# A change to a kernel

A Trainium2 kernel in raw Bass. Each change is traced through the code before it is run; then its result is given, and at the end why.

## The inputs

The reference program's inputs, by name, type and shape:

~~~text
x: float32 [16, 128, 512]
ctx_512: float32 [16, 128, 128]
L0_xattn_Wq: float32 [512, 512]
L0_xattn_Wkv_expand: float32 [1024, 128]
L0_xattn_Wout: float32 [512, 512]
L0_ffn_Wg: float32 [8, 512]
L0_ffn_W1: float32 [8, 256, 512]
L0_ffn_W2: float32 [8, 512, 256]
L0_ffn_W3: float32 [8, 256, 512]
L0_ffn_bias: float32 [8]
L1_ffn_gate_w: float32 [2816, 512]
L1_ffn_down_w: float32 [512, 1408]
L1_ffn_gate_norm_w: float32 [512]
L1_ffn_down_norm_w: float32 [1408]
~~~

## The kernel

This version passes the check below. Parts that the changes do not touch are left out, as marked.

~~~python
from contextlib import ExitStack
import concourse.bass as bass
from concourse import mybir
P = 128
ALU = mybir.AluOpType
ACT = mybir.ActivationFunctionType
AX = mybir.AxisListType
F32 = mybir.dt.float32
BF16 = mybir.dt.bfloat16
I32 = mybir.dt.int32
U32 = mybir.dt.uint32
B = 16
H = 512
HC = H // P
L = 128
EPS = 1e-5
NH0, HD0 = 16, 32
E, FF = 8, 256
FC = FF // P
QH, KVH, HD1 = 32, 8, 16
GROUP = QH // KVH
INTER = 1408
IC = INTER // P
GATE_TILES = 2 * INTER // P
SLOT_TILES = (2 * B * P + E * (P - 1)) // P + 1
SLOT_TILES += SLOT_TILES % 2
SLOTS = SLOT_TILES * P
REGION = B * P + P
ZERO_ROW = E * REGION
NEG = -3.0e38
BIG = 3.0e38
ROUND = 12582912.0
GATE_ABS = GATE_TILES * H // B
DOWN_ABS = HC * INTER // B
CHUNKS = [(0, 512), (512, 512), (1024, 384)]
HG = 4
def need(eng, sem, value, alone=False):
    if isinstance(value, int) and value <= 0:
        return
    eng.wait_ge(sem, value)
    if alone and not isinstance(value, int):
        eng.nop(nofuse=True)
def at(t, i, *rest):
    if isinstance(i, int):
        return t[(slice(None), i) + rest]
    ap = t[(slice(None), bass.ds(i, 1)) + rest]
    n = len(ap.shape)
    names = " ".join("abcdef"[k] for k in range(n - 2))
    return ap.rearrange(f"p o {names} -> p (o a) {names[2:]}" if n > 2 else "p o -> p o")
def bodies(eng, count, body, head=1, tail=1):
    for b in range(2 * head):
        body(b, b % 2, b // 2)
    with eng.Fori(head, count // 2 - tail) as j:
        for p in range(2):
            body(j * 2 + p, p, j)
    for b in range(count - 2 * tail, count):
        body(b, b % 2, b // 2)
class Steps:
    def __init__(self, eng, sem, per=0, alone=False):
        self.eng, self.sem, self.per, self.alone, self.first, self.base, self.n = eng, sem, per, alone, 0, 0, 0
    def loop(self, per):
        self.first, self.per, self.alone = self.n, per, True
    def body(self, b):
        self.base, self.n = b * self.per + self.first, 0
    def mark(self, ins):
        ins.then_inc(self.sem, 1)
        self.n += 1
        return self.base + self.n
    def then(self, ins):
        need(self.eng, self.sem, self.mark(ins), self.alone)
    def end(self):
        rest = self.per - self.n
        assert rest >= 0, (self.n, self.per)
        if rest:
            self.eng.drain().then_inc(self.sem, rest)
        self.n = self.per
        self.eng.wait_ge(self.sem, self.base + self.n)
def decoder_kernel(nc, x, ctx, Wq, Wkv, Wout, Wg, W1, W2, W3, bias, gate_w, down_w, gnorm, dnorm, out):
    slots_in = nc.dram_tensor("slots_in", [ZERO_ROW + P, H], F32, kind="Internal").ap()
    slots_out = nc.dram_tensor("slots_out", [SLOTS, H], F32, kind="Internal").ap()
    with ExitStack() as stack:
        def sb(name, shape, dt=F32):
            return stack.enter_context(nc.sbuf_tensor(name, shape, dt))
        def sem(name):
            return stack.enter_context(nc.semaphore(name))
        m = {}
        m["X"] = sb("X", [P, B, H])
        m["CTX"] = sb("CTX", [P, B, L])
        m["ident"] = sb("ident", [P, P])
        m["identb"] = sb("identb", [P, P], BF16)
        m["absum"] = sb("absum", [P, 2, B])
        m["ones"] = sb("ones", [P, P])
        m["half"] = sb("half", [P, 1])
        m["pos"] = sb("pos", [P, 2, B], U32)
        m["wt"] = sb("wt", [P, 2, B])
# ... lines 96 to 99 left out
        with ExitStack() as moe:
            m["first"] = []
            m["sem"] = lambda name: m["first"].append(moe.enter_context(nc.semaphore(name))) or m["first"][-1]
            m["W13T"] = moe.enter_context(nc.sbuf_tensor("W13T", [P, E, HC, 2 * FF], F32))
            m["W2T"] = moe.enter_context(nc.sbuf_tensor("W2T", [P, E, FC, H], F32))
            for name, shape, dt in (
                    ("prob", [P, B, E], F32),
                    ("pick", [P, 2, B, E], F32),
                    ("row_in", [P, 2, B], F32),
                    ("cum", [P, E], BF16),
                    ("tri", [P, P], BF16), ("onesb", [P, P], BF16),
                    ("iota", [P, SLOT_TILES], F32), ("ebase", [P, E], F32)):
                m[name] = moe.enter_context(nc.sbuf_tensor(name, shape, dt))
            layer0_attention(nc, m, x, ctx, Wq, Wkv, Wout, Wg, W1, W2, W3, bias, gate_w, down_w, slots_in)
            m["sem"] = sem
            experts(nc, m, gate_w, down_w, slots_in, slots_out)
        layer1(nc, m, slots_out, gnorm, dnorm, out)
def layer0_attention(nc, m, x, ctx, Wq, Wkv, Wout, Wg, W1, W2, W3, bias, gate_w, down_w, slots_in):
    X, CTX, ident, identb = m["X"], m["CTX"], m["ident"], m["identb"]
# ... lines 119 to 121 left out
    NB = B + 4
    RANK = 64
    with ExitStack() as stack:
        def sb(name, shape, dt=F32):
            return stack.enter_context(nc.sbuf_tensor("a_" + name, shape, dt))
        def sem(name):
            return m["sem"]("a_" + name)
# ... lines 129 to 137 left out
        pre = W13T[:, 0:2, :, :].rearrange("p e c n -> p (e c) n")
        prekv = W13T[:, 2, 0:2, :].rearrange("p c (t n) -> p (c t) n", n=P)
# ... lines 140 to 142 left out
        xn = sb("xn", [P, H])
        xn2 = sb("xn2", [P, 2, H])
        brow = sb("brow", [P, E])
        order = sb("order", [P, E])
        ex = sb("ex", [P, E])
        rk = sb("rk", [P, E])
        pr = sb("pr", [P, E])
        score = sb("score", [P, E])
        mark = sb("mark", [P, E])
        best = sb("best", [P, 1])
        pk = sb("pk", [P, 2, E])
        both = sb("both", [P, E], BF16)
        row = sb("row", [P, 2, E])
        rowf = sb("rowf", [P, 2])
        slot = sb("slot", [P, 2, 2], U32)
        xT = sb("xT", [P, HC, P])
        x2T = sb("x2T", [P, HC, P])
        qT = sb("qT", [P, 2, HC, P])
        kT = sb("kT", [P, 2, HC, P])
        V = sb("V", [P, 2, NH0, HD0 + 1])
        mx = sb("mx", [P, 2, HG])
        spare = m["R"][:, 2 * (2 * HC * H + 2 * H):][:, 0:12 * H + 4 * P].bitcast(F32)
        D = spare[:, 0:2 * H].rearrange("p (g h k) -> p g h k", g=2, h=HG)
        PT = spare[:, 2 * H:4 * H].rearrange("p (g h k) -> p g h k", g=2, h=HG)
        On = spare[:, 4 * H:5 * H]
        OT = spare[:, 5 * H:6 * H].rearrange("p (c n) -> p c n", c=HC)
        cx = spare[:, 6 * H:6 * H + P]
        ctxT = spare[:, 6 * H + P:6 * H + 2 * P]
        rden = sb("rden", [P, 2, 8])
        st = sb("st", [P, 2, 6])
        mv1 = sb("mv1", [P, 2])
        rs1 = sb("rs1", [P, 1])
        mv2 = sb("mv2", [P, 2])
        rs2 = sb("rs2", [P, 1])
        S = [bank("S0"), bank("S1")]
        T = [bank("T0"), bank("T1")]
# ... lines 179 to 185 stand in the diff
        pre_t, pre_e = sem("pre_t"), sem("pre_e")
        front = ["xT", "cT", "K", "Q", "V"]
        att = ["T0", "T1", "T2", "T3", "W0", "W1", "W2"]
        tail = ["OT", "x2T"]
        ready = {k: sem("ready_" + k) for k in front + att + tail}
        evac = {k: sem("evac_" + k) for k in front + att + tail}
        s_done, s_max, s_sub, s_exp = sem("s_done"), sem("s_max"), sem("s_sub"), sem("s_exp")
        pv_done, o_done = sem("pv_done"), sem("o_done")
        rstd1_done, rstd2_done = sem("rstd1_done"), sem("rstd2_done")
        stats1, stats2, xn_done, xn2_done = sem("stats1"), sem("stats2"), sem("xn_done"), sem("xn2_done")
        y_done, x2_done, r_done = sem("y_done"), sem("x2_done"), sem("r_done")
        abs_done, cx_done = sem("abs_done"), sem("cx_done")
        ex_done, rank_done, rk_done, both_done, counted, kept, row_done, slot_done = (
            sem(k) for k in ("ex_done", "rank_done", "rk_done", "both_done", "counted", "kept", "row_done",
                             "slot_done"))
        sent = m["sent"]
        dve_steps, pool_steps = sem("dve_steps"), sem("pool_steps")
        def count(kind, b):
            return b + 1 if kind in front else b if kind in att else b - 1
        def routed(b, k):
            return not isinstance(b, int) or 0 <= b - k < B
        def has(kind, b):
            if not isinstance(b, int):
                return True
            return 0 <= count(kind, b) - 1 < B
        ring = {"T": ["T0", "xT", "T1", "OT", "T2", "T3", "x2T"], "F": ["cT", "K", "Q", "W0", "V", "W1", "W2"]}
        where = {k: (r, i) for r, ks in ring.items() for i, k in enumerate(ks)}
        def before(kind, b):
            r, i = where[kind]
            ks, back = ring[r], 2 if r == "T" else 1
            while True:
                i -= back
                if i < 0:
                    i, b = i + len(ks), b - 1
                if has(ks[i], b) or (isinstance(b, int) and b < 0):
                    return ks[i], b
        def tbank(kind, p):
            return T[(p * len(ring["T"]) + where[kind][1]) % 2]
        pre_jobs = [("q", r) for r in range(HC)] + [("kv", r) for r in range(2)] + [("o", r) for r in range(HC)] \
            + [("g", 0)]
        block = stack.enter_context(nc.Block())
# ... lines 227 to 238 stand in the diff
                if has("W0", b):
                    need(sp, ready["W2"], b - 1)
                    rows = slice(e_half * P, (e_half + 1) * P)
                    if isinstance(e, int):
                        w1, w3, w2 = W1[e], W3[e], W2[e]
                    else:
                        w1, w3, w2 = (w[bass.ds(e, 1)].rearrange("o a b -> (o a) b") for w in (W1, W3, W2))
                    sp.dma_start(wn[:, 0, :], w1[rows, :]).then_inc(ld_stage, 16)
                    sp.dma_start(wn[:, 1, :], w3[rows, :]).then_inc(ld_stage, 16)
                    sp.dma_start(wn[:, 2, :].rearrange("p (t n) -> p t n", n=P),
                                 w2[:, rows].rearrange("(t p) n -> p t n", p=P)).then_inc(ld_stage, 16)
                if has("xT", b):
                    need(sp, abs_done, b)
                    gf = gate_w.rearrange("(p a) b -> p (a b)", p=P)
                    df = down_w.rearrange("(p a) b -> p (a b)", p=P)
                    sp.dma_start(absn[:, 0:GATE_ABS], gf[:, bass.ds(b * GATE_ABS, GATE_ABS)]).then_inc(ld_abs, 16)
                    sp.dma_start(absn[:, GATE_ABS:], df[:, bass.ds(b * DOWN_ABS, DOWN_ABS)]).then_inc(ld_abs, 16)
                if isinstance(b, int) and b == 1:
                    sp.wait_ge(zeroed, 1)
                    sp.dma_start(slots_in[ZERO_ROW:ZERO_ROW + P, :], zero).then_inc(filled, 16)
            bodies(sp, NB, body, head=2, tail=3)
            sp.wait_ge(filled, 16)
        @block.gpsimd
        def _(pool):
            step = Steps(pool, pool_steps)
            step.then(pool.memset(ident[:], 0.0))
            pool.affine_select(out=ident[:], in_=ident[:], compare_op=ALU.not_equal, fill=1.0, base=0,
                               pattern=[[-1, P]], channel_multiplier=1).then_inc(consts, 1)
            step.then(pool.memset(mask4[:], 0.0))
            pool.affine_select(out=mask4[:], in_=mask4[:], compare_op=ALU.is_ge, fill=NEG, base=0,
                               pattern=[[0, HG], [-1, P]], channel_multiplier=1).then_inc(consts, 1)
            pool.memset(half[:], -0.5).then_inc(consts, 1)
            pool.memset(V[:, :, :, HD0:HD0 + 1], 1.0).then_inc(consts, 1)
            pool.memset(ones[:], 1.0).then_inc(consts, 1)
            pool.memset(zero, 0.0).then_inc(zeroed, 1)
            pool.wait_ge(consts, 5)
            pool.tensor_copy(identb[:], ident[:]).then_inc(consts, 1)
            pool.memset(onesb[:], 1.0).then_inc(consts, 1)
            pool.memset(cum[:], 0.0).then_inc(consts, 1)
            pool.wait_ge(consts, 8)
            pool.affine_select(out=tri[:], in_=onesb[:], compare_op=ALU.is_ge, fill=0.0, base=-1,
                               pattern=[[1, P]], channel_multiplier=-1).then_inc(consts, 1)
            pool.wait_ge(consts, 9)
            def front(b):
                need(pool, ready["cT"], b, True)
                pool.tensor_copy(cx[:], at(CTX, b)).then_inc(cx_done, 1)
                need(pool, stats1, b + 1, True)
# ... lines 286 to 293 stand in the diff
                if routed(b, 4):
                    need(pool, rk_done, b - 3, True)
                    pool.tensor_tensor(cum[:], cum[:], both[:], ALU.add).then_inc(counted, 1)
                    need(pool, row_done, b - 3, True)
                    need(pool, sent[p], 32 * (j - 2), True)
                    step.then(pool.tensor_copy(slot[:, p, :], rowf[:]))
                    for c in range(2):
                        pool.indirect_dma_start(out=slots_in, out_offset=bass.IndirectOffsetOnAxis(
                            ap=slot[:, p, c:c + 1], axis=0), in_=xn2[:, p, :], in_offset=None).then_inc(sent[p], 16)
                    pool.tensor_copy(m["row_in"][:, :, bass.ds(b - 4, 1)].rearrange("p c o -> p (c o)"), rowf[:]
                                     ).then_inc(slot_done, 1)
                if has("xT", b + 1):
                    front(b + 1)
                if has("OT", b):
                    need(pool, stats2, b - 1, True)
                    need(pool, xn2_done, b - 2, True)
                    step.then(pool.tensor_scalar(rs2[:], mv2[:, 1:2], EPS, None, ALU.add))
                    pool.tensor_tensor(rs2[:], rs2[:], half[:], ALU.pow).then_inc(rstd2_done, 1)
                if routed(b, 3):
                    need(pool, both_done, b - 2, True)
                    pool.tensor_copy(m["pick"][:, :, bass.ds(b - 3, 1), :].rearrange("p c o e -> p c (o e)"), pk[:]
                                     ).then_inc(kept, 1)
                    pool.tensor_copy(at(m["prob"], b - 3), pr[:]).then_inc(kept, 1)
                step.end()
            bodies(pool, NB, body, head=2, tail=3)
            for q in range(2):
                pool.wait_ge(sent[q], 32 * B // 2)
# ... lines 321 to 328 stand in the diff
                if kind == "g":
                    for c in range(HC):
                        last = pe.transpose(bk[:, c * E:(c + 1) * E], preg[:, c * P:(c + 1) * P], ident[0:E, 0:E])
                else:
                    for c in range(4):
                        src = (pre[:, r, c * P:(c + 1) * P] if kind == "q" else prekv[:, 4 * r + c, :] if kind == "kv"
                               else pre[:, HC + r, c * P:(c + 1) * P])
                        last = pe.transpose(bk[:, c * P:(c + 1) * P], src, ident[:])
                last.then_inc(pre_t, 1)
            pe.wait_ge(pre_e, len(pre_jobs))
            def free(kind, b):
                k, bb = before(kind, b)
                need(pe, evac[k], count(k, bb))
            def scores(b, p, g):
                q = 1 - p
                n = 4 * b - 4 + g
                need(pe, s_sub, n - 1)
                if g == 0:
                    pe.wait_ge(evac["Q"], b)
                    pe.wait_ge(evac["K"], b)
                bk, rows = S[g % 2], slice(HD0 * g, HD0 * (g + 1))
                pe.matmul(bk[:], identb[:], mask4[:].rearrange("p a b -> p (a b)"), start=True, stop=False)
                for c in range(HG):
                    last = pe.matmul(bk[:, c * P:(c + 1) * P], qT[rows, q, c, :], kT[rows, q, c, :],
                                     start=False, stop=(c == HG - 1), tile_position=(HD0 * g, 0))
                last.then_inc(s_done, 1)
            def probs_t(b, p, g):
                pe.wait_ge(s_exp, 4 * b - 3 + g)
                free(f"T{g}", b)
                bk = tbank(f"T{g}", p)
                for j in range(HG):
                    last = pe.transpose(bk[:, j * P:(j + 1) * P], D[:, g % 2, j, :], ident[:])
                last.then_inc(ready[f"T{g}"], 1)
            def pv(b, p, g):
                q = 1 - p
                pe.wait_ge(evac[f"T{g}"], b)
                if g == 0:
# ... lines 366 to 459 left out
            bodies(pe, NB, body, head=2, tail=3)
        @block.scalar
        def _(act):
            for n, (kind, r) in enumerate(pre_jobs):
# ... lines 464 to 467 left out
                elif kind == "kv":
# ... lines 469 to 486 left out
            def weights(b, p, j, k):
                e, half_e = j - 1 + p, 1 - p
                if k == 2 and isinstance(b, int) and b == B:
# ... lines 490 to 544 left out
            bodies(act, NB, body, head=2, tail=3)
        @block.vector
        def _(dve):
# ... lines 548 to 552 left out
                dve.tensor_scalar(dst, src, mv[:, 0:1], rs[:], ALU.subtract, ALU.mult).then_inc(signal, 1)
            def softmax_head(b, g):
                n = 4 * b - 4 + g
                dve.wait_ge(s_done, n + 1)
                bk = S[g % 2][:].rearrange("p (h k) -> p h k", h=HG)
                dve.tensor_reduce(mx[:, g % 2, :], bk, AX.X, ALU.max).then_inc(s_max, 1)
                dve.wait_ge(s_max, n + 1)
                if g >= 2:
                    dve.wait_ge(ready[f"T{g - 2}"], b)
                else:
                    need(dve, ready[f"T{g + 2}"], b - 1)
                dve.tensor_tensor(D[:, g % 2], bk, mx[:, g % 2, :, None].broadcast_to([P, HG, P]),
                                  ALU.subtract).then_inc(s_sub, 1)
            def out_half(b, p, k):
                q = 1 - p
                dve.wait_ge(pv_done, 4 * b - 4 + 2 * k + 2)
                bk = O[k][:, 0:8 * (HD0 + 1)].rearrange("p (h d) -> p h d", h=8)
                step.then(dve.reciprocal(rden[:, k, :], bk[:, :, HD0]))
                need(dve, ready["OT"], b - 1)
                four = "p (g c) d -> p g c d"
                rd = rden[:, k, :, None].broadcast_to([P, 8, HD0])
                dve.tensor_tensor(On.rearrange("p (c g d) -> p g c d", g=HG, d=HD0)[:, 2 * k:2 * k + 2],
                                  bk[:, :, 0:HD0].rearrange(four, g=2), rd.rearrange(four, g=2),
                                  ALU.mult).then_inc(o_done, 1)
            def front(b):
                if isinstance(b, int) and b < 2:
                    dve.wait_ge(ld_x[b], 16)
                ln_stats(at(X, b), mv1[:], 0, stats1)
            def front_norm(b):
                need(dve, rstd1_done, b + 1)
                need(dve, ready["xT"], b)
                normalise(xn[:], at(X, b), mv1, rs1, xn_done)
            front(0)
            front_norm(0)
            dve.wait_ge(consts, 9)
            step.then(dve.tensor_tensor_scan(iota[:], ones[:, 0:SLOT_TILES], ones[:, 0:SLOT_TILES], -1.0,
# ... lines 589 to 595 stand in the diff
                step.then(dve.scalar_tensor_tensor(mark[:], score[:], best[:], order[:], ALU.is_ge, ALU.mult))
                step.then(dve.tensor_reduce(best[:], mark[:], AX.X, ALU.max))
                step.then(dve.tensor_scalar(pk[:, c, :], mark[:], best[:], None, ALU.is_equal))
            def body(b, p, j):
                a, f, t, r = has("T0", b), has("xT", b), has("OT", b), routed(b, 3)
                step.body(b)
                if a:
                    softmax_head(b, 2)
                if routed(b, 4):
                    dve.wait_ge(rk_done, b - 3)
                    step.then(dve.tensor_tensor(rk[:], rk[:], ebase[:], ALU.add))
                    step.then(dve.tensor_tensor(row[:], pk[:], rk[:, None, :].broadcast_to([P, 2, E]), ALU.mult))
                    need(dve, slot_done, b - 4)
                    dve.tensor_reduce(rowf[:], row[:], AX.X, ALU.add).then_inc(row_done, 1)
                    dve.wait_ge(row_done, b - 3)
                if has("xT", b + 1):
                    need(dve, xn_done, b + 1)
                    front(b + 1)
                if r:
                    dve.wait_ge(ex_done, b - 2)
                    step.then(dve.tensor_scalar(mark[:], ex[:], 1.0, None, ALU.add))
                    need(dve, kept, 2 * (b - 3))
                    step.then(dve.reciprocal(pr[:], mark[:]))
                    step.then(dve.tensor_tensor(score[:], pr[:], brow[:], ALU.add))
                if a:
                    softmax_head(b, 3)
                if has("xT", b + 1):
                    front_norm(b + 1)
                if r:
                    pick(0)
                    step.then(dve.scalar_tensor_tensor(score[:], pk[:, 0, :], -BIG, score[:], ALU.mult, ALU.add))
                if f:
                    dve.wait_ge(ld_abs, 32 * (b + 1))
                    bb = bass.ds(b, 1)
                    step.mark(dve.tensor_reduce(m["absum"][:, 0, bb], absn[:, 0:GATE_ABS], AX.X, ALU.add,
                                                apply_absolute_value=True))
# ... lines 632 to 657 left out
            bodies(dve, NB, body, head=2, tail=3)
def experts(nc, m, gate_w, down_w, slots_in, slots_out):
# ... lines 660 to 664 left out
    NB = SLOT_TILES + 2
    with ExitStack() as stack:
        def sb(name, shape, dt=F32):
            return stack.enter_context(nc.sbuf_tensor("e_" + name, shape, dt))
        def sem(name):
            return m["sem"]("e_" + name)
        def bank(name, dt=F32):
            return stack.enter_context(nc.psum_tensor("e_" + name, [P, 2048 // mybir.dt.size(dt)], dt))
        tmp = sb("tmp", [P, B, E])
        den = sb("den", [P, B])
        rows = sb("rows", [P, B])
# ... lines 676 to 682 left out
        over = sb("over", [1, SLOT_TILES, E])
        te = sb("te", [1, SLOT_TILES, E])
        who = sb("who", [1, SLOT_TILES])
        first = sb("first", [1, SLOT_TILES])
        start = sb("start", [1, SLOT_TILES], I32)
        which = sb("which", [1, SLOT_TILES], I32)
        asum = sb("asum", [P, 2])
        xg = sb("xg", [P, 2, H])
        y = sb("y", [P, 2, H])
        xT = sb("xT", [P, 2, HC, P])
        sg = sb("sg", [P, FF])
        g = sb("g", [P, 2, FF])
        gT = sb("gT", [P, FC, P])
        wst = sb("wst", [P, 2, H])
        wr = sb("wr", [P, H])
        wq = sb("wq", [P, 2, H], BF16)
        XB = [bank("X0"), bank("X1")]
        GB = bank("G")
        HB = [bank("H0"), bank("H1")]
        YB = [bank("Y0"), bank("Y1")]
        WB = bank("W", BF16)
        s_sum, s_cnt, s_rows, s_table, padded, steps = (
            sem(k) for k in ("sum", "cnt", "rows", "table", "padded", "steps"))
        ld_xg = [sem("ld_xg0"), sem("ld_xg1")]
        ld_wst = [sem("ld_wst0"), sem("ld_wst1")]
        x_t, x_e, h_done, silu_done, g_done, g_t, g_e, y_done, y_e = (
            sem(k) for k in ("x_t", "x_e", "h_done", "silu_done", "g_done", "g_t", "g_e", "y_done", "y_e"))
        stored = [sem("stored0"), sem("stored1")]
        wq_r, wq_m, wq_done, wq_t, wq_e = (sem(k) for k in ("wq_r", "wq_m", "wq_done", "wq_t", "wq_e"))
        def run(eng, body):
            jobs = GATE_TILES + IC
            assert GATE_TILES % 2 == 0 and jobs < SLOT_TILES
            for b in range(4):
                body(b, b % 2, b // 2, "gate")
            with eng.Fori(2, GATE_TILES // 2) as j:
                for p in range(2):
                    body(j * 2 + p, p, j, "gate")
            with eng.Fori(GATE_TILES // 2, jobs // 2) as j:
                for p in range(2):
                    body(j * 2 + p, p, j, "down")
            j = jobs // 2
            if jobs % 2:
                body(2 * j, 0, j, "down")
                body(2 * j + 1, 1, j, None)
                j += 1
            with eng.Fori(j, NB // 2 - 1) as j:
                for p in range(2):
                    body(j * 2 + p, p, j, None)
            for p in range(2):
                body(NB - 2 + p, p, NB // 2 - 1, None)
        def stage(b, k):
            return not isinstance(b, int) or 0 <= b - k < SLOT_TILES
        block = stack.enter_context(nc.Block())
        @block.sync
        def _(sp):
            for s in m["first"]:
                sp.sem_clear(s)
            def body(b, p, j, job):
                if job:
                    need(sp, wq_r, b - 1)
                    if job == "gate":
                        sp.dma_start(wst[:, p, :], gate_w[bass.ds(b * P, P), :]).then_inc(ld_wst[p], 16)
                    else:
                        sp.dma_start(wst[:, p, :].rearrange("p (t n) -> p t n", n=P),
                                     down_w[:, bass.ds((b - GATE_TILES) * P, P)].rearrange("(t p) n -> p t n", p=P)
                                     ).then_inc(ld_wst[p], 16)
# ... lines 749 to 758 stand in the diff
                    sp.dma_start(slots_out[bass.ds((b - 3) * P, P), :], y[:, 1 - p, :]).then_inc(stored[1 - p], 16)
            run(sp, body)
            sp.wait_ge(y_e, SLOT_TILES)
            sp.dma_start(slots_out[(SLOT_TILES - 1) * P:, :], y[:, (SLOT_TILES - 1) % 2, :]
                         ).then_inc(stored[(SLOT_TILES - 1) % 2], 16)
            for p in range(2):
                sp.wait_ge(stored[p], 16 * SLOT_TILES // 2)
        @block.gpsimd
        def _(pool):
            pool.memset(zeros[:], 0.0).then_inc(s_rows, 1)
            pool.wait_ge(s_rows, 2)
            for e in range(E):
                pool.indirect_dma_start(out=slots_in, out_offset=bass.IndirectOffsetOnAxis(
                    ap=idx[:, e:e + 1], axis=0), in_=zeros[:], in_offset=None).then_inc(padded, 16)
            pool.wait_ge(padded, 16 * E)
        @block.tensor
        def _(pe):
            pe.matmul(XB[1][:, 0:E], m["onesb"][:], m["cum"][:], start=True, stop=True).then_inc(s_cnt, 1)
            pe.wait_ge(s_sum, 1)
            pe.matmul(YB[0][:, 0:2], ones[:], asum[:], start=True, stop=True).then_inc(s_cnt, 1)
            pe.wait_ge(s_table, 1)
            def expert(i):
                pe.nop(nofuse=True)
                return pe.value_load(which[0:1, bass.ds(i, 1)], min_val=0, max_val=E - 1)
            def body(b, p, j, job):
                if stage(b, 2):
                    pe.wait_ge(g_done, b - 1)
                    need(pe, g_e, b - 2)
                    for c in range(FC):
                        last = pe.transpose(GB[:, c * P:(c + 1) * P], g[:, p, c * P:(c + 1) * P], ident[:])
                    last.then_inc(g_t, 1)
                if stage(b, 0):
                    pe.wait_ge(ld_xg[p], 16 * (j + 1))
                    need(pe, x_e, b - 1)
                    for c in range(HC):
                        last = pe.transpose(XB[p][:, c * P:(c + 1) * P], xg[:, p, c * P:(c + 1) * P], ident[:])
                    last.then_inc(x_t, 1)
                if stage(b, 1):
                    pe.wait_ge(x_e, b)
                    need(pe, g_done, b - 2)
                    e = expert(b - 1)
                    for c in range(HC):
                        last = pe.matmul(HB[1 - p][:], xT[:, 1 - p, c, :], at(W13T, e, c), start=(c == 0),
                                         stop=(c == HC - 1))
                    last.then_inc(h_done, 1)
                if job:
                    pe.wait_ge(wq_done, b + 1)
                    need(pe, wq_e, b)
                    for c in range(4):
                        last = pe.transpose(WB[:, c * P:(c + 1) * P], wq[:, p, c * P:(c + 1) * P], identb[:])
                    last.then_inc(wq_t, 1)
                if stage(b, 2):
                    pe.wait_ge(g_e, b - 1)
                    need(pe, y_e, b - 2)
                    e = expert(b - 2)
                    for c in range(FC):
                        last = pe.matmul(YB[p][:], gT[:, c, :], at(W2T, e, c), start=(c == 0), stop=(c == FC - 1))
                    last.then_inc(y_done, 1)
            run(pe, body)
        @block.scalar
        def _(act):
            def body(b, p, j, job):
                if stage(b, 2):
                    act.wait_ge(g_t, b - 1)
                    need(act, y_done, b - 2)
                    act.copy(gT[:], GB[:, 0:FF].rearrange("p (c n) -> p c n", c=FC)).then_inc(g_e, 1)
                if stage(b, 0):
                    act.wait_ge(x_t, b + 1)
                    need(act, h_done, b - 1)
                    act.copy(xT[:, p], XB[p][:].rearrange("p (c n) -> p c n", c=HC)).then_inc(x_e, 1)
                if stage(b, 1):
                    act.wait_ge(h_done, b)
                    need(act, g_done, b - 1)
                    act.activation(sg[:], HB[1 - p][:, 0:FF], ACT.Silu).then_inc(silu_done, 1)
                if job:
                    act.wait_ge(wq_t, b + 1)
                    src = WB[:, 0:H]
                    if job == "gate":
                        act.copy(gateT[:, :, bass.ds(b * P, P)], src.rearrange("p (c n) -> p c n", c=HC)).then_inc(wq_e, 1)
                    else:
                        act.copy(at(downT, b - GATE_TILES), src).then_inc(wq_e, 1)
            run(act, body)
        @block.vector
        def _(dve):
# ... lines 843 to 853 left out
            def over_tiles(t):
                return t[0:1, None, :].broadcast_to([1, SLOT_TILES, E])
            then(dve.tensor_tensor(over[:], over_tiles(upto), iota[0:1, :, None].broadcast_to([1, SLOT_TILES, E]),
# ... lines 857 to 859 left out
            dve.tensor_scalar(which[:], who[:], float(E - 1), None, ALU.min).then_inc(s_table, 1)
# ... lines 861 to 872 left out
            for c in range(2):
                then(dve.tensor_tensor(tmp[:], m["pick"][:, c], delta[:, None, :].broadcast_to([P, B, E]), ALU.mult))
# ... lines 875 to 880 left out
            then(dve.tensor_tensor(m["wt"][:], m["wt"][:], den[:, None, :].broadcast_to([P, 2, B]), ALU.mult))
            def body(b, p, j, job):
                if job:
                    k = 0 if job == "gate" else 1
                    dve.wait_ge(ld_wst[p], 16 * (j + 1))
                    need(dve, wq_done, b)
                    dve.tensor_scalar(wr[:], wst[:, p, :], m["wscale"][:, k:k + 1], ROUND, ALU.mult,
                                      ALU.add).then_inc(wq_r, 1)
                    dve.wait_ge(wq_r, b + 1)
                    need(dve, wq_t, b - 1)
                    dve.tensor_scalar(wr[:], wr[:], -ROUND, 1.0, ALU.add, ALU.min).then_inc(wq_m, 1)
                    dve.wait_ge(wq_m, b + 1)
                    dve.tensor_scalar(wq[:, p, :], wr[:], -1.0, None, ALU.max).then_inc(wq_done, 1)
                if stage(b, 1):
                    dve.wait_ge(silu_done, b)
                    need(dve, g_t, b - 2)
                    dve.tensor_tensor(g[:, 1 - p, :], HB[1 - p][:, FF:2 * FF], sg[:], ALU.mult).then_inc(g_done, 1)
                if stage(b, 2):
                    dve.wait_ge(y_done, b - 1)
                    need(dve, stored[p], 16 * (j - 1))
                    dve.tensor_copy(y[:, p, :], YB[p][:]).then_inc(y_e, 1)
            run(dve, body)
def layer1(nc, m, slots_out, gnorm, dnorm, out):
    X, CTX, ident, identb, half = m["X"], m["CTX"], m["ident"], m["identb"], m["half"]
# ... lines 905 to 907 left out
    NB = B + 4
# ... lines 909 to 911 left out
    with ExitStack() as stack:
        def sb(name, shape, dt=F32):
            return stack.enter_context(nc.sbuf_tensor("c_" + name, shape, dt))
        def sem(name):
            return m["sem"]("c_" + name)
# ... lines 917 to 963 left out
        stored = [sem("stored0"), sem("stored1")]
# ... lines 965 to 980 left out
        def stage(b, k):
            return not isinstance(b, int) or 0 <= b - k < B
# ... lines 983 to 994 left out
        def _(sp):
            sp.dma_start(g1[:], gnorm.rearrange("(a n) -> a n", a=1).broadcast_to([P, H])).then_inc(ld_g, 16)
            sp.dma_start(g2[:], dnorm.rearrange("(a n) -> a n", a=1).broadcast_to([P, INTER])).then_inc(ld_g, 16)
            def body(b, p, j):
                if stage(b, 4):
                    sp.wait_ge(out_done, b - 3)
                    sp.dma_start(out[bass.ds(b - 4, 1)].rearrange("o p d -> (o p) d"), xo[:, p, :]
                                 ).then_inc(stored[p], 16)
            bodies(sp, NB, body, head=2, tail=3)
            for p in range(2):
                sp.wait_ge(stored[p], 16 * B // 2)
        @block.gpsimd
        def _(pool):
            step = Steps(pool, pool_steps, alone=True)
            def gather(b, p):
                need(pool, x3_done, b - 1, True)
                pool.tensor_copy(slot[:, p, :], m["pos"][:, :, bass.ds(b, 1)].rearrange("p c o -> p (c o)")
                                 ).then_inc(slot_set, 1)
                need(pool, slot_set, b + 1, True)
                for c in range(2):
                    pool.indirect_dma_start(out=yg[:, p, c, :], out_offset=None, in_=slots_out,
                                            in_offset=bass.IndirectOffsetOnAxis(
                                                ap=slot[:, p, c:c + 1], axis=0)).then_inc(gathered[p], 16)
            def residual(b, k):
                need(pool, o_done, 2 * b - 1 + k, True)
                xb = X[:, b - 1, k * 256:(k + 1) * 256] if isinstance(b, int) else (
                    X[:, bass.ds(b - 1, 1), k * 256:(k + 1) * 256].rearrange("p o n -> p (o n)"))
# ... lines 1022 to 1045 left out
            def body(b, p, j):
                f, a, u, d, e = (stage(b, k) for k in range(5))
                step.body(b)
                if f:
                    need(pool, pv_done, 8 * b - 8, True)
                    pool.tensor_copy(V[:, p, :, 0:HD1],
                                     at(CTX, b).rearrange("p (k d) -> p k d", d=HD1)).then_inc(v_done, 1)
                if d:
                    c2, v2, r2, f2 = (hn[:, k:k + 1] for k in range(4))
                    need(pool, mh_done, b - 3, True)
                    step.then(pool.tensor_tensor(c2, dqg[:, 1 - p, 0:1], dqg[:, 1 - p, 1:2], ALU.mult))
                    step.then(pool.tensor_tensor(v2, c2, c2, ALU.mult))
                if u:
                    need(pool, stats4, b - 1, True)
                    need(pool, mq_done, b - 2, True)
                    r, v, f3, g = (nrm[:, k:k + 1] for k in range(4))
                    step.then(pool.tensor_scalar(v, mv4[:, 1:2], EPS, None, ALU.add))
                    step.then(pool.tensor_tensor(r, v, half[:], ALU.pow))
                    step.then(pool.tensor_tensor(f3, r, r, ALU.mult))
                    step.then(pool.tensor_scalar(f3, f3, mv4[:, 1:2], EPS, ALU.mult, ALU.add))
                    step.then(pool.tensor_tensor(f3, f3, half[:], ALU.pow))
                    pool.tensor_tensor(g, r, f3, ALU.mult).then_inc(nrm_done, 1)
                if d:
                    need(pool, ss_done, b - 2, True)
                    step.then(pool.tensor_scalar(v2, v2, ss[:], 1.0 / INTER, ALU.mult, ALU.mult))
                    step.then(pool.tensor_scalar(v2, v2, EPS, None, ALU.add))
                    step.then(pool.tensor_tensor(r2, v2, half[:], ALU.pow))
                    pool.tensor_tensor(f2, r2, c2, ALU.mult).then_inc(hn_done, 1)
                if d:
                    need(pool, mh_done, b - 2, True)
                    pool.tensor_scalar(hg[:], hg[:], ah[:, 2:3], ROUND, ALU.mult, ALU.add).then_inc(hr_done, 1)
                if stage(b + 1, 0):
                    gather(b + 1, 1 - p)
                if u:
                    weighted(b, 0)
                if a:
                    residual(b, 0)
                if u:
                    weighted(b, 1)
                if stage(b + 1, 0):
                    front(b + 1)
                if u:
                    weighted(b, 2)
                if a:
                    residual(b, 1)
                step.end()
            bodies(pool, NB, body, head=2, tail=3)
        @block.tensor
        def _(pe):
# ... lines 1095 to 1152 left out
            def down(b, first, end):
                if first == 0:
                    pe.wait_ge(evac["hTb"], b - 3)
                    pe.wait_ge(h_done, 3 * (b - 2) if stage(b, 3) else 3 * B)
# ... lines 1157 to 1223 left out
            bodies(pe, NB, body, head=2, tail=3)
        @block.scalar
        def _(act):
# ... lines 1227 to 1301 left out
            bodies(act, NB, body, head=2, tail=3)
        @block.vector
        def _(dve):
            step = Steps(dve, dve_steps, alone=True)
            dve.wait_ge(ld_g, 32)
            def front(b, p, j):
                xf = at(X, b)
                dve.wait_ge(gathered[p], 32 * (j + 1))
                dve.scalar_tensor_tensor(xf, yg[:, p, 0, :], m["wt"][:, 0, bass.ds(b, 1)], xf, ALU.mult,
                                         ALU.add).then_inc(x3_a, 1)
                dve.wait_ge(x3_a, b + 1)
                dve.scalar_tensor_tensor(xf, yg[:, p, 1, :], m["wt"][:, 1, bass.ds(b, 1)], xf, ALU.mult,
# ... lines 1314 to 1320 left out
            def body(b, p, j):
# ... lines 1322 to 1409 left out
                if e:
                    dve.wait_ge(down_done, b - 3)
                    need(dve, stored[p], 16 * (j - 2))
# ... lines 1413 to 1431 left out
            bodies(dve, NB, body, head=2, tail=3)
_INS = ['x', 'ctx_512', 'L0_xattn_Wq', 'L0_xattn_Wkv_expand', 'L0_xattn_Wout', 'L0_ffn_Wg', 'L0_ffn_W1', 'L0_ffn_W2',
        'L0_ffn_W3', 'L0_ffn_bias', 'L1_ffn_gate_w', 'L1_ffn_down_w', 'L1_ffn_gate_norm_w', 'L1_ffn_down_norm_w']
def kernel(**inputs):
# ... lines 1436 to 1445 left out
    out = nc.dram_tensor("out", (B, P, H), _mybir.dt.float32, kind="ExternalOutput").ap()
# ... lines 1447 to 1452 left out
~~~

## The check

Each version is built for the chip and then run in the instruction-level simulator with its race detector on. The run must end, and the outputs must be finite and agree with the reference within bounds. A version can fail by a data race, a semaphore race, a deadlock, NaN or inf, wrong values, a read of memory that it has not written, or a refusal by the build. The simulator fills memory that was never written with NaN and refuses most reads of bytes that still belong to an earlier tile. The race detector takes semaphore waits and drains, with what follows from them, as order. Queue order serves between TensorE's matmuls and transposes, except in the row-tile case below; on another engine it does not order a compute instruction's write after an earlier compute instruction's read, whatever the distance. It also counts as data races, when nothing orders them, two engines on one PSUM bank and 32-partition quadrant, reads included; two matmuls from different row tiles of one tiling mode into one bank and quadrant; and two Pool instructions in which different Q7 cores both read or both write the same 16 partitions, the cores being counted from each operand's start partition. A wait on an engine's compute instruction covers its earlier compute instructions. Most reads of SBUF or PSUM bytes last written under another tensor's name are refused, padding included.

## Change 1, to the kernel above

~~~diff
--- before.py
+++ after.py
@@ -179,7 +179,8 @@
         Fb = bank("F")
         Dk = bank("Dk")
         O = [bank("O0"), bank("O1")]
-        ld_x, ld_ctx, ld_w = [sem("ld_x0"), sem("ld_x1")], sem("ld_ctx"), sem("ld_w")
+        ld_x, ld_ctx = [sem("ld_x0"), sem("ld_x1")], [sem("ld_ctx0"), sem("ld_ctx1")]
+        ld_wq, ld_wkv, ld_w = sem("ld_wq"), sem("ld_wkv"), sem("ld_w")
         ld_stage, ld_abs = sem("ld_stage"), sem("ld_abs")
         zeroed, filled = sem("zeroed"), sem("filled")
         consts, consts_dve = sem("consts"), sem("consts_dve")
@@ -227,12 +228,13 @@
         @block.sync
         def _(sp):
             sp.dma_start(X[:, 0:2, :], x[0:2].rearrange("b p d -> p b d")).then_inc(ld_x[0], 16)
-            sp.dma_start(CTX[:], ctx.rearrange("b p d -> p b d")).then_inc(ld_ctx, 16)
-            sp.dma_start(pre[:, 0:HC, :], Wq.rearrange("(t p) n -> p t n", p=P)).then_inc(ld_w, 16)
-            sp.dma_start(prekv, Wkv.rearrange("(t p) n -> p t n", p=P)).then_inc(ld_w, 16)
+            sp.dma_start(pre[:, 0:HC, :], Wq.rearrange("(t p) n -> p t n", p=P)).then_inc(ld_wq, 16)
+            sp.dma_start(prekv, Wkv.rearrange("(t p) n -> p t n", p=P)).then_inc(ld_wkv, 16)
+            sp.dma_start(CTX[:, 0:1, :], ctx[0:1].rearrange("b p d -> p b d")).then_inc(ld_ctx[0], 16)
             sp.dma_start(pre[:, HC:2 * HC, :], Wout.rearrange("(t p) n -> p t n", p=P)).then_inc(ld_w, 16)
             sp.dma_start(preg, Wg).then_inc(ld_w, 16)
             sp.dma_start(brow[:], bias.rearrange("(a n) -> a n", a=1).broadcast_to([P, E])).then_inc(ld_w, 16)
+            sp.dma_start(CTX[:, 1:B, :], ctx[1:B].rearrange("b p d -> p b d")).then_inc(ld_ctx[1], 16)
             sp.dma_start(X[:, 2:B, :], x[2:B].rearrange("b p d -> p b d")).then_inc(ld_x[1], 16)
             def body(b, p, j):
                 e, e_half = j - 1 + p, 1 - p
@@ -286,8 +288,9 @@
                 need(pool, xn_done, b, True)
                 step.then(pool.tensor_scalar(rs1[:], mv1[:, 1:2], EPS, None, ALU.add))
                 pool.tensor_tensor(rs1[:], rs1[:], half[:], ALU.pow).then_inc(rstd1_done, 1)
-            pool.wait_ge(ld_ctx, 16)
+            pool.wait_ge(ld_ctx[0], 16)
             front(0)
+            pool.wait_ge(ld_ctx[1], 16)
             step.loop(4)
             def body(b, p, j):
                 step.body(b)
@@ -321,8 +324,9 @@
         @block.tensor
         def _(pe):
             pe.wait_ge(consts, 9)
-            pe.wait_ge(ld_w, 80)
             for n, (kind, r) in enumerate(pre_jobs):
+                if r == 0 and kind != "g":
+                    pe.wait_ge(*{"q": (ld_wq, 16), "kv": (ld_wkv, 16), "o": (ld_w, 48)}[kind])
                 if n >= 2:
                     pe.wait_ge(pre_e, n - 1)
                 bk = T[n % 2]
@@ -589,7 +593,7 @@
                                              ALU.mult, ALU.add))
             step.then(dve.tensor_scalar(ebase[:], iota[:, 0:E], float(REGION), None, ALU.mult))
             dve.tensor_scalar(order[:], iota[:, 0:E], -1.0, float(E), ALU.mult, ALU.add).then_inc(consts_dve, 1)
-            dve.wait_ge(ld_w, 80)
+            dve.wait_ge(ld_w, 48)
             step.loop(19)
             def pick(c):
                 step.then(dve.tensor_reduce(best[:], score[:], AX.X, ALU.max))
@@ -749,10 +753,11 @@
                 if stage(b, 0):
                     if isinstance(b, int) and b == 0:
                         sp.wait_ge(s_table, 2)
-                        sp.wait_ge(padded, 16 * E)
                     need(sp, x_t, b - 1)
                     sp.nop(nofuse=True)
+                    e = sp.value_load(which[0:1, bass.ds(b, 1)], min_val=0, max_val=E - 1)
                     row = sp.value_load(start[0:1, bass.ds(b, 1)], min_val=0, max_val=ZERO_ROW)
+                    sp.wait_ge(padded, 16 * (e + 1))
                     sp.dma_start(xg[:, p, :], slots_in[bass.ds(row, P), :]).then_inc(ld_xg[p], 16)
                 if stage(b, 3):
                     sp.wait_ge(y_e, b - 2)
~~~

### Trace

1. Hunks in order.
- Semaphores: `ld_ctx` becomes a list of two; `ld_wq` and `ld_wkv` are new; `ld_w` now serves three loads.
- SP preamble: Wq goes to `ld_wq`, Wkv to `ld_wkv`, `CTX[:, 0:1]` to `ld_ctx[0]`, `CTX[:, 1:B]` to `ld_ctx[1]`; Wout, Wg and bias go to `ld_w`.
- Pool: `front(0)` follows `ld_ctx[0]`, and the loop follows `ld_ctx[1]`.
- PE: one wait for 80 becomes a wait at r == 0 of "q", "kv" and "o".
- DVE: 80 becomes 48.
- Experts, SP: `padded >= 16 * E` at b == 0 is removed. Each body loads `e` from `which` and waits `padded >= 16 * (e + 1)`.

2. Semaphore supply. Three names are added, all made by `sem`, so all are listed in `m["first"]` and cleared by `sp.sem_clear(s)` in the experts block. Could a load still be in flight at the clear? `ld_ctx[0]`, `ld_ctx[1]`, `ld_wq`, `ld_wkv` and `ld_w` are each waited at their full count inside the first block. The names printed for layer 0 are below the 256 on the core, of which some are reserved. This is closed by those waits.

3. CTX. Pool's `front(0)` reads `at(CTX, 0)`. The bytes come from the DMA on `ld_ctx[0]`, the only one on that semaphore, and 16 is its full count. `body(0)` calls `front(1)`, which reads `CTX[:, 1]`; `pool.wait_ge(ld_ctx[1], 16)` stands before `bodies`. The middle trip b = 8 and the last front, 15, come after the same wait. The two destinations, elements 0 to 127 and 128 to 2047 of each partition, are disjoint. Layer 1 reads CTX in a later block.

4. Weight loads on PE. `pre_jobs` is q0..q3, kv0, kv1, o0..o3, g0.
- n = 0 waits `ld_wq` 16, and q0..q3 read `pre[:, 0..3]`.
- n = 4 waits `ld_wkv` 16; kv0 reads prekv 0..3 and kv1 reads 4..7, both from one DMA.
- n = 6 waits `ld_w` 48, which is Wout, Wg and bias complete (3 x 16).
- g0 has r == 0 but is excluded; it reads `preg` after n = 6 on the same queue.
No partial count occurs, since 48 is the sum of all the increments on `ld_w`.

5. Do later writers lose an order that the 80 gave? Experts' weights overwrite `pre` in W13T only after transposes that PE issues past `pe.wait_ge(pre_e, len(pre_jobs))`. By then n = 0, 4 and 6 have waited for all five loads. The ScalarE evacuations follow `pre_t`. ScalarE's copy lines are partly left out, but the order through PE stands. The staging DMA into `wn` has the same waits as earlier.

6. DVE. `dve.wait_ge(ld_w, 48)` is needed for `brow`, first read in `score`. 48 is the full count again, so bias has landed. A leftover 80 would hang, but both printed waits are changed.

7. Experts, the value loads. `which` is written by DVE with `.then_inc(s_table, 1)`. PE waits `s_table` 1 for it, and SP waits 2 at b == 0. Every increment up to 2 is DVE's on one table semaphore, so `which` and `start` are both written before SP reads them. `[0:1, bass.ds(b, 1)]` stays below SLOT_TILES through the loop bounds and, in the unrolled bodies, `stage(b, 0)`. `e` lies in 0..7, so the waited value lies in 16..128. Total increments are 8 x 16 = 128, so no wait is out of reach. There is no hang here.

8. Experts, the wait on `padded`. The Pool code is `for e in range(E): pool.indirect_dma_start(out=slots_in, ... in_=zeros[:]).then_inc(padded, 16)`, with no wait between trips. All eight scatters can be in flight together on a single semaphore. The only Pool wait is `padded, 16 * E`, after the loop. The question is what `padded >= 16` says on SP.

9. By hand: tile 0 normally has e = 0, giving a wait for 16. The Trainium skill's DMA page says a SWDGE transfer posts +1 from each of 16 engines, which finish independently, and that two DMAs in flight on one semaphore can fill the count for each other. So 16 can be 12 increments from scatter 0 and 4 from scatter 1. With e = 3 the wait for 64 is met by any mixture of the eight scatters' increments. Only e = 7 (128) names a unique set.

10. Is there an order from the queue? The same page states that DMAs through one engine and queue start in order but may write out of order, and that nothing orders them across the 16 engines. So issue order on Pool does not close it. Elsewhere in this kernel shared counts are full ones: `sent[p]` is waited at `32 * (j - 2)` before each new pair, and `ld_abs` at `32 * (b + 1)` with `abs_done` ahead of the next pair.

11. What follows. The load `xg[:, p, :] <- slots_in[bass.ds(row, P), :]` for expert 0 can read its padding rows before scatter 0 lands. It also runs beside scatters 1..7 into the same DRAM tensor. If an indirect write is counted over all of `slots_in`, this is a data race as well. The exact rows in `idx` are in lines left out. The wait, however, is met before the load is issued, and its fault does not depend on those rows.

12. Could the first wait be harmless because all scatters finished earlier? SP is held only by `s_table` 2, while Pool starts the scatters after `s_rows` 2; neither orders the completion of the scatters before SP's wait. A detector that looks at order rather than timing sees later scatters' increments unordered with a wait for 16.

13. Weighing. The preamble hunks close with full-count waits. The partial wait on `padded` with eight unordered increments is met at b = 0 for any e below 7, on every schedule. The data race on `slots_in` comes just after it, at the DMA. The forecast is a semaphore race at `sp.wait_ge(padded, 16 * (e + 1))`, with a data race as the runner-up.

Verdict before the run: it fails with a semaphore race (chance of passing: 7 in 100).

### Result

The version failed with a semaphore race.

~~~text
SemaphoreRace: SP (I-10089) waits for semaphore $176 e_padded >= 16, which can be met by Pool (I-3952) (incremented it to 16) and also by Pool (I-3973) (incremented it to 128): on hardware the wait may pass after either.
~~~

## Trying a fix

Steps 8, 9 and 12 found this fault: the message's `e_padded` >= 16 on SP is the wait for `16 * (e + 1)`, and Pool's I-3952 (to 16) and I-3973 (to 128) belong to unordered scatters. A repair must order each scatter's increments after the previous full count.

~~~diff
--- before.py
+++ after.py
@@ -776,5 +776,5 @@
                 pool.indirect_dma_start(out=slots_in, out_offset=bass.IndirectOffsetOnAxis(
                     ap=idx[:, e:e + 1], axis=0), in_=zeros[:], in_offset=None).then_inc(padded, 16)
-            pool.wait_ge(padded, 16 * E)
+                pool.wait_ge(padded, 16 * (e + 1))
         @block.tensor
         def _(pe):
~~~

Each scatter is now issued after the previous 16 increments, so SP's count names scatters 0 to `e`, and later increments follow the counted ones. The last trip still waits for 128. The remaining risk is a data race between a load and a later scatter on `slots_in`. Regions are `REGION` rows apart and likely disjoint. A pass is likely. Chance of passing: 86 in 100.

The patched version passed the check.

The pass confirms that ordering each scatter after the previous full count removes the semaphore race, and that the check finds no data race between a load of `xg` and the scatters still to come. It was not run on a chip. The patch cures the fault and keeps the wait per expert, but gives up the overlap of the eight scatters. That the regions are disjoint was a guess at the left-out lines of `idx`. The word "must" in the try is too strict: an increment that SP's wait does not count is also safe when it is ordered after that wait.

## Why change 1 failed

The rule that decides the case is the one of step 9, from the Trainium skill's DMA page: increments of DMAs in flight on one semaphore can fill the count for each other. Before the change, `sp.wait_ge(padded, 16 * E)` asked for the total, which needs every increment.

On a chip nothing in the partial wait stops the load of `slots_in` from starting with padding rows still unwritten. Whether that would change the outputs was not tested.

The trace in hindsight. Steps 8, 9 and 12 decided it, and they hold. Step 8 is loose in "The only Pool wait is `padded, 16 * E`": Pool also has `pool.wait_ge(s_rows, 2)` before the loop, as step 12 says.

Step 7's "Every increment up to 2 is DVE's" rests partly on left-out lines. Of step 11, the second data race is not borne out: in the patched version later scatters may still run beside a load, and the check passes, so a scatter is not counted over all of `slots_in`. The race with the load's own padding rows was not reported by a run and depends on the unseen `idx`.

To carry over. When a wait for the full total of a semaphore is split into smaller counts, check that every increment which a smaller count leaves out is ordered after that wait or after the increments that it counts. DMAs that are counted together may be in flight together, but one that is left out may not be in flight beside them.
